# Output path: the residual goes to DRAM from the ring and the gated product is accumulated onto it by DMA

A Trainium2 kernel in raw Bass, reviewed for correctness before it was run.

## The reference

~~~python
import numpy as np
import jax
import jax.numpy as jnp
def _softmax(x, axis=-1):
    return jax.nn.softmax(x, axis=axis)
def _gelu(x):
    return jax.nn.gelu(x, approximate=True)
def _silu(x):
    return jax.nn.silu(x)
def _sigmoid(x):
    return jax.nn.sigmoid(x)
def _layernorm(x, axis=-1, eps=1e-05):
    m = jnp.mean(x, axis=axis, keepdims=True)
    v = jnp.var(x, axis=axis, keepdims=True)
    return (x - m) / jnp.sqrt(v + eps)
def _scatter_add(tgt, idx, src, axis=0):
    return tgt.at[idx].add(src)
def _segment_sum(src, seg, n):
    return jax.ops.segment_sum(src, seg, n)
kernel_name = 'mk_xattn_ffn_d1_seqx_r2_5da952'
def setup_inputs(seed: int=0):
    np.random.seed(seed)
    _w = jnp.asarray
    def _rec_inputs():
        import jax
        import jax.numpy as jnp
        _rk = jax.random.key(seed)
        x = -0.0003929 + 0.9999 * jax.random.normal(jax.random.fold_in(_rk, 1), (16, 512, 512), jnp.float32)
        _lenS = 512 - jax.random.randint(jax.random.fold_in(_rk, 7), (16,), 0, max(1, 512 // 4) + 1, jnp.int32)
        _lenS2 = 512 - jax.random.randint(jax.random.fold_in(_rk, 8), (16,), 0, max(1, 512 // 4) + 1, jnp.int32)
        _ctx_2048P = jax.random.normal(jax.random.fold_in(_rk, 11), (16, 16, 1024), jnp.float32)
        _ctx_2048c = jax.random.dirichlet(jax.random.fold_in(_rk, 511), 0.3 * jnp.ones((16,), jnp.float32), (16, 512))
        _ctx_2048t = jnp.einsum('bsk,bkd->bsd', _ctx_2048c, _ctx_2048P)
        _ctx_2048t = _ctx_2048t * jax.lax.rsqrt(jnp.mean(jnp.square(_ctx_2048t)) + 1e-12) * 0.953939
        ctx_2048 = 4.13588e-05 + 0.999923 * (_ctx_2048t + 0.3 * jax.random.normal(jax.random.fold_in(_rk, 611), (16, 512, 1024), jnp.float32))
        _validS = jnp.arange(512)[None, :] < _lenS[:, None]
        _validS2 = jnp.arange(512)[None, :] < _lenS2[:, None]
        _causal = jnp.tril(jnp.ones((512, 512), dtype=bool))
        mask_BxS2_if0 = jnp.where(jnp.ones((16, 512), dtype=bool), 4, 0).astype(jnp.int32)
        return (x, ctx_2048, mask_BxS2_if0)
    x, ctx_2048, mask_BxS2_if0 = _rec_inputs()
    def _L0_xattn_setup():
        import jax, jax.numpy as jnp
        import numpy as np
        B, L, P = (4, 2048, 512)
        D_MODEL = 512
        D_GLOBAL = 1024
        HEADDIM = 32
        EPSILON = 0.001
        RMS_EPS = 1e-05
        def rmsnorm(x, g, eps=RMS_EPS):
            var = jnp.mean(jnp.square(x), axis=-1, keepdims=True)
            return x * jax.lax.rsqrt(var + eps) * g
        def _hnet_depool(h, h_patch_full, patch_lens):
            h_patch = h_patch_full[..., :D_MODEL]
            bsz, plen = (h_patch.shape[0], h_patch.shape[1])
            seqlen = h.shape[1]
            logp = jnp.full((bsz, plen), -EPSILON, dtype=jnp.float32)
            bidx = jnp.cumsum(patch_lens, axis=1) - 1
            boundary_mask = jnp.zeros((bsz, seqlen), dtype=jnp.int32)
            boundary_mask = boundary_mask.at[jnp.arange(bsz)[:, None], bidx].set(1)
            dt = (-jnp.log(-jnp.expm1(logp))).astype(h_patch.dtype)
            x = h_patch / dt[..., None]
            n_heads = D_MODEL // HEADDIM
            A = -jnp.ones((n_heads,), dtype=jnp.float32)
            bcoef = jnp.exp(logp).astype(h_patch.dtype)
            x4 = x.reshape(bsz, plen, n_heads, HEADDIM)
            a = jnp.exp(dt[:, :, None] * A[None, None, :])
            u = (dt * bcoef)[:, :, None, None] * x4
            a_b = jnp.broadcast_to(a[..., None], u.shape)
            def comb(lft, rgt):
                aL, uL = lft
                aR, uR = rgt
                return (aL * aR, uL * aR + uR)
            _, s = jax.lax.associative_scan(comb, (a_b, u), axis=1)
            depool = s.reshape(bsz, plen, D_MODEL)
            plug = jnp.clip(jnp.cumsum(boundary_mask, axis=1) - 1, 0, plen - 1)
            depool_out = depool[jnp.arange(bsz)[:, None], plug]
            return depool_out + h
        key = jax.random.key(seed)
        k1, k2, k3, k4 = jax.random.split(key, 4)
        embeds = jax.random.normal(k1, (B, L, D_MODEL), dtype=jnp.float32)
        patch_embeds = jax.random.normal(k2, (B, P, D_GLOBAL), dtype=jnp.float32)
        patch_lens = jnp.full((B, P), L // P, dtype=jnp.int64)
        W_in = jax.random.normal(k3, (D_MODEL, D_MODEL), dtype=jnp.float32) * 0.02
        b_in = jnp.zeros((D_MODEL,), dtype=jnp.float32)
        g_res = jnp.ones((D_MODEL,), dtype=jnp.float32)
        g_init = jnp.ones((D_GLOBAL,), dtype=jnp.float32)
        return {'embeds': embeds, 'patch_embeds': patch_embeds, 'patch_lens': patch_lens, 'W_in': W_in, 'b_in': b_in, 'g_res': g_res, 'g_init': g_init}
    _L0_xattn_all = _L0_xattn_setup()
    _L0_xattn_in = {k: v for k, v in _L0_xattn_all.items() if k in ('W_in', 'b_in', 'g_res', 'g_init')}
    del _L0_xattn_all
    def _L0_ffn_setup():
        import jax, jax.numpy as jnp
        import numpy as np
        DIM = 512
        def _reference_tuple_inner(x, W_r, W_k, W_v, mu_r, mu_k):
            B, T, C = x.shape
            x_prev = jnp.concatenate([jnp.zeros((B, 1, C), x.dtype), x[:, :-1, :]], axis=1)
            xr = mu_r * x + (1.0 - mu_r) * x_prev
            xk = mu_k * x + (1.0 - mu_k) * x_prev
            r = jax.nn.sigmoid(jnp.einsum('btc,dc->btd', xr, W_r))
            k = jnp.einsum('btc,dc->btd', xk, W_k)
            k_act = jnp.square(jax.nn.relu(k))
            out = r * jnp.einsum('btc,dc->btd', k_act, W_v)
            new_state = x[:, -1, :]
            return (out, new_state)
        key = jax.random.key(seed)
        ks = jax.random.split(key, 6)
        B, T, C = (8, 1024, DIM)
        x = jax.random.normal(ks[0], (B, T, C), dtype=jnp.float32)
        s = 1.0 / np.sqrt(C)
        W_r = jax.random.uniform(ks[1], (C, C), jnp.float32, -s, s)
        W_k = jax.random.uniform(ks[2], (C, C), jnp.float32, -s, s)
        W_v = jax.random.uniform(ks[3], (C, C), jnp.float32, -s, s)
        mu_r = jax.random.uniform(ks[4], (C,), jnp.float32)
        mu_k = jax.random.uniform(ks[5], (C,), jnp.float32)
        return {'x': x, 'W_r': W_r, 'W_k': W_k, 'W_v': W_v, 'mu_r': mu_r, 'mu_k': mu_k}
    _L0_ffn_all = _L0_ffn_setup()
    _L0_ffn_in = {k: v for k, v in _L0_ffn_all.items() if k in ('W_r', 'W_k', 'W_v', 'mu_r', 'mu_k')}
    del _L0_ffn_all
    return {'x': x, 'ctx_2048': ctx_2048, 'mask_BxS2_if0': mask_BxS2_if0, 'L0_xattn_W_in': _L0_xattn_in['W_in'], 'L0_xattn_b_in': _L0_xattn_in['b_in'], 'L0_xattn_g_res': _L0_xattn_in['g_res'], 'L0_xattn_g_init': _L0_xattn_in['g_init'], 'L0_ffn_W_r': _L0_ffn_in['W_r'], 'L0_ffn_W_k': _L0_ffn_in['W_k'], 'L0_ffn_W_v': _L0_ffn_in['W_v'], 'L0_ffn_mu_r': _L0_ffn_in['mu_r'], 'L0_ffn_mu_k': _L0_ffn_in['mu_k']}
def reference(x, ctx_2048, mask_BxS2_if0, L0_xattn_W_in, L0_xattn_b_in, L0_xattn_g_res, L0_xattn_g_init, L0_ffn_W_r, L0_ffn_W_k, L0_ffn_W_v, L0_ffn_mu_r, L0_ffn_mu_k):
    import jax
    import jax.numpy as jnp
    def _L0_xattn_ref(embeds, patch_embeds, patch_lens, W_in, b_in, g_res, g_init):
        import jax, jax.numpy as jnp
        import numpy as np
        B, L, P = (4, 2048, 512)
        D_MODEL = 512
        D_GLOBAL = 1024
        HEADDIM = 32
        EPSILON = 0.001
        RMS_EPS = 1e-05
        def rmsnorm(x, g, eps=RMS_EPS):
            var = jnp.mean(jnp.square(x), axis=-1, keepdims=True)
            return x * jax.lax.rsqrt(var + eps) * g
        def _hnet_depool(h, h_patch_full, patch_lens):
            h_patch = h_patch_full[..., :D_MODEL]
            bsz, plen = (h_patch.shape[0], h_patch.shape[1])
            seqlen = h.shape[1]
            logp = jnp.full((bsz, plen), -EPSILON, dtype=jnp.float32)
            bidx = jnp.cumsum(patch_lens, axis=1) - 1
            boundary_mask = jnp.zeros((bsz, seqlen), dtype=jnp.int32)
            boundary_mask = boundary_mask.at[jnp.arange(bsz)[:, None], bidx].set(1)
            dt = (-jnp.log(-jnp.expm1(logp))).astype(h_patch.dtype)
            x = h_patch / dt[..., None]
            n_heads = D_MODEL // HEADDIM
            A = -jnp.ones((n_heads,), dtype=jnp.float32)
            bcoef = jnp.exp(logp).astype(h_patch.dtype)
            x4 = x.reshape(bsz, plen, n_heads, HEADDIM)
            a = jnp.exp(dt[:, :, None] * A[None, None, :])
            u = (dt * bcoef)[:, :, None, None] * x4
            a_b = jnp.broadcast_to(a[..., None], u.shape)
            def comb(lft, rgt):
                aL, uL = lft
                aR, uR = rgt
                return (aL * aR, uL * aR + uR)
            _, s = jax.lax.associative_scan(comb, (a_b, u), axis=1)
            depool = s.reshape(bsz, plen, D_MODEL)
            plug = jnp.clip(jnp.cumsum(boundary_mask, axis=1) - 1, 0, plen - 1)
            depool_out = depool[jnp.arange(bsz)[:, None], plug]
            return depool_out + h
        h = rmsnorm(embeds, g_res)
        h = jnp.einsum('bld,ed->ble', h, W_in) + b_in
        h_patch = rmsnorm(patch_embeds, g_init)
        return _hnet_depool(h, h_patch, patch_lens)
    def _L0_ffn_ref(x, W_r, W_k, W_v, mu_r, mu_k):
        import jax, jax.numpy as jnp
        import numpy as np
        DIM = 512
        def _reference_tuple_inner(x, W_r, W_k, W_v, mu_r, mu_k):
            B, T, C = x.shape
            x_prev = jnp.concatenate([jnp.zeros((B, 1, C), x.dtype), x[:, :-1, :]], axis=1)
            xr = mu_r * x + (1.0 - mu_r) * x_prev
            xk = mu_k * x + (1.0 - mu_k) * x_prev
            r = jax.nn.sigmoid(jnp.einsum('btc,dc->btd', xr, W_r))
            k = jnp.einsum('btc,dc->btd', xk, W_k)
            k_act = jnp.square(jax.nn.relu(k))
            out = r * jnp.einsum('btc,dc->btd', k_act, W_v)
            new_state = x[:, -1, :]
            return (out, new_state)
        return _reference_tuple_inner(x, W_r, W_k, W_v, mu_r, mu_k)[0]
    x = x + _L0_xattn_ref(_layernorm(x, axis=-1), ctx_2048, mask_BxS2_if0, L0_xattn_W_in, L0_xattn_b_in, L0_xattn_g_res, L0_xattn_g_init)
    x = x + _L0_ffn_ref(_layernorm(x, axis=-1), L0_ffn_W_r, L0_ffn_W_k, L0_ffn_W_v, L0_ffn_mu_r, L0_ffn_mu_k)
    return x
_drawn_inputs = setup_inputs
def setup_inputs(seed=0):
    import zlib
    import numpy as np
    out = dict(_drawn_inputs(seed))
    spreads = {'L0_xattn_b_in': (0.0, 0.1), 'L0_xattn_g_res': (1.0, 0.2), 'L0_xattn_g_init': (1.0, 0.2)}
    factors = {'L0_ffn_W_r': 3.705, 'L0_ffn_mu_r': 8.0}
    for name, (base, spread) in spreads.items():
        noise = np.random.default_rng([zlib.crc32(name.encode()), seed]).standard_normal(out[name].shape)
        drawn = base * np.exp(spread * noise) if base else spread * noise
        out[name] = jnp.asarray(drawn.astype(out[name].dtype))
    for name, factor in factors.items():
        out[name] = (out[name] * factor).astype(out[name].dtype)
    return out
~~~

## The kernel before

This version passed the check below.

Parts that the change does not touch are left out, as marked.

~~~python
import math
from contextlib import ExitStack
import numpy as np
import concourse.bass as bass
from concourse import mybir
F32 = mybir.dt.float32
F32R = mybir.dt.float32r
BF16 = mybir.dt.bfloat16
I32 = mybir.dt.int32
U32 = mybir.dt.uint32
ALU = mybir.AluOpType
ACT = mybir.ActivationFunctionType
P = 128
LN_EPS = 1e-5
RMS_EPS = 1e-5
EPSILON = 0.001
RING = 3
class Batch:
    def __init__(self, q, off):
        self.q, self.off = q + off // RING if isinstance(q, int) else q, off
        if isinstance(q, int):
            self.off = off % RING
        self.fixed = isinstance(q, int)
        self.slot = off % RING
    def number(self):
        return self.q * RING + self.off
    def plus(self, n):
# ... lines 28 to 30 left out
    def exists(self, count):
        return not self.fixed or 0 <= self.number() < count
def reached(eng, semaphore, batch, per_batch, done):
    value = batch.number() * per_batch + done
    if isinstance(value, int) and value <= 0:
        return
    eng.wait_ge(semaphore, value)
def hold(eng, passed):
    eng.sem_inc(passed, 1)
def batches(eng, iteration, count):
    rounds = (count - 4) // RING
    for n in range(-1, 1):
        iteration(Batch(0, n))
    with eng.Fori(0, rounds) as q:
        for off in range(1, RING + 1):
            iteration(Batch(q, off))
    for n in range(rounds * RING + 1, count):
        iteration(Batch(0, n))
def decay_powers():
    one = np.float32(1.0)
    dt = np.float32(-math.log(-math.expm1(float(np.float32(-EPSILON)))))
    a = np.float32(math.exp(-float(dt)))
    powers = [one]
    while powers[-1] * a > np.finfo(np.float32).tiny:
        powers.append(powers[-1] * a)
    return [float(p) for p in powers]
def build(nc, x, x_turned, ctx, patch_lens, w_in, b_in, g_res, g_init, w_r, w_k, w_v, mu_r, mu_k, out):
    B, S, D = x.shape
    DG = ctx.shape[2]
    C = D // P
    T = S // P
    H16, W32 = 16, 32
    LAST = B - 1
    SCAN = 3
    assert D == 512 and S == 512 and DG == 2 * D and B == 16 and H16 * W32 == S
    powers = decay_powers()
    input_gain = math.exp(-EPSILON)
    with ExitStack() as stack:
        def sb(name, shape, dt=F32):
            return stack.enter_context(nc.sbuf_tensor(name, shape, dt))
        def sem(name):
            return stack.enter_context(nc.semaphore(name))
        def sems(names):
            return [sem(name) for name in names.split()]
        bank = [stack.enter_context(nc.psum_tensor(f"bank{i}", [P, 512], F32)) for i in range(8)]
        mask_rows = nc.dram_tensor("mask_rows", [B, S], F32, kind="Internal").ap()
        s_rows = nc.dram_tensor("s_rows", [S, D], F32, kind="Internal").ap()
        wt_hi = [sb(f"w{n}_hi", [P, C, D], F32R) for n in "irkv"]
        wt_lo = [sb(f"w{n}_lo", [P, C, D], F32R) for n in "irkv"]
        WIN, WR, WK, WV = range(4)
        ring = [sb(f"ring{i}", [P, T, D]) for i in range(RING)]
        xt = sb("xt", [P, C, S])
        xt_hi, xt_lo = sb("xt_hi", [P, C, S], F32R), sb("xt_lo", [P, C, S], F32R)
        normed = sb("normed", [P, T, D])
        turned = sb("turned", [P, C, S + 1])
        xk_hi, xk_lo = sb("xk_hi", [P, C, S], F32R), sb("xk_lo", [P, C, S], F32R)
        xr_hi, xr_lo = sb("xr_hi", [P, C, S], F32R), sb("xr_lo", [P, C, S], F32R)
        gate = sb("gate", [P, T, D])
        scratch = sb("scratch", [P, 4, S])
        ctx_rows = sb("ctx_rows", [P, DG])
        u = sb("u", [P, D])
        u_hi, u_lo = sb("u_hi", [P, D], F32R), sb("u_lo", [P, D], F32R)
        scanned, far_scanned = sb("scanned", [P, D]), sb("far_scanned", [P, D])
        bias = sb("bias", [P, D])
        g_ctx = sb("g_ctx", [P, D])
        ident = sb("ident", [P, P])
        average = sb("average", [P, P])
        decay = sb("decay", [P, 2, P])
        decay_hi, decay_lo = sb("decay_hi", [P, 2, P], F32R), sb("decay_lo", [P, 2, P], F32R)
        mus = sb("mus", [P, 4, C])
        g_cols = sb("g_cols", [P, C])
        count_i = sb("count_i", [P, W32], I32)
        half = sb("half", [P, T])
        bn_a, mv_a, rs_a = (sb(f"{n}_a", [P, T, k]) for n, k in (("bn", 6), ("mv", 2), ("rs", 1)))
        v_a = sb("v_a", [P, RING, T])
        bn_b, mv_b, v_b, rs_b = (sb(f"{n}_b", [P, T, k]) for n, k in (("bn", 6), ("mv", 2), ("v", 1), ("rs", 1)))
        bn_c, mv_c, v_c, rs_c = (sb(f"{n}_c", [P, k]) for n, k in (("bn", 12), ("mv", 2), ("v", 2), ("rs", 1)))
        far_table = sb("far_table", [1, 2 * B], I32)
        far_f = sb("far_f", [1, 3, B])
        index_i = sb("index_i", [P, 3, T * B], I32)
        patch_of, patch_now = sb("patch_of", [P, B, T], U32), sb("patch_now", [P, T], U32)
        lens = [normed[0:B, 0:2, :].rearrange("p a b -> p (a b)").bitcast(I32),
                normed[0:B, 2:4, :].rearrange("p a b -> p (a b)").bitcast(I32)]
        index_f, index_s = u[0:B, :], far_scanned[0:B, :]
        mask = normed[0:H16, 0, :]
        mask_b, ones_b, sums_b, plug_b = (far_scanned[0:B, :], normed[0:B, 1, :], normed[0:B, 2, :], normed[0:B, 3, :])
        low_hot = scratch[:, 0:2, :].rearrange("p a b -> p (a b)").bitcast(BF16).rearrange("p (n w) -> p n w", w=W32)
        high_hot = scratch[:, 2, :].bitcast(BF16).rearrange("p (n h) -> p n h", h=H16)
        def f32(ap):
            return ap.bitcast(F32)
        staged = [gate, turned[:, :, 1:S + 1], ring[2], gate]
        lens_loaded, bias_loaded, g_ctx_loaded, mus_loaded, g_loaded = sems("lens_loaded bias_loaded g_ctx_loaded mus_loaded g_loaded")
        w_loaded = [sem(f"w_loaded{i}") for i in range(4)]
        x_loaded = [sem(f"x_loaded{i}") for i in range(RING)]
        xt_loaded, ctx_loaded = sems("xt_loaded ctx_loaded")
        half_ready, ident_ready, average_ready, counts_ready, decay_ready, decay_hi_ready, decay_lo_ready = sems(
            "half_ready ident_ready average_ready counts_ready decay_ready decay_hi_ready decay_lo_ready")
        zero_ready, ones_ready, zeros_ready, s_zeroed, g_ready, mus_ready = sems("zero_ready ones_ready zeros_ready s_zeroed g_ready mus_ready")
        pad_ready, plug_step, index_turned, hots_ready, mask_counted, mask_copied, mask_stored, mask_loaded = sems(
            "pad_ready plug_step index_turned hots_ready mask_counted mask_copied mask_stored mask_loaded")
        plug_turned, patches_ready, table_ready = sems("plug_turned patches_ready table_ready")
        g_applied, w_averaged, w_centred = sems("g_applied w_averaged w_centred")
        w_hi_ready, w_lo_ready = ([sem(f"w{n}_{part}_ready") for n in "irkv"] for part in ("hi", "lo"))
        bn_a_done, mv_a_done, v_a_done, rs_a_done, first_half_read = sems("bn_a_done mv_a_done v_a_done rs_a_done first_half_read")
        xt_hi_ready, xt_lo_ready, proj_done, x2_ready = sems("xt_hi_ready xt_lo_ready proj_done x2_ready")
        bn_c_done, mv_c_done, ms_c_done, v_c_done, rs_c_done = sems("bn_c_done mv_c_done ms_c_done v_c_done rs_c_done")
        u_ready, u_hi_ready, u_lo_ready, s_done, s_copied, s_stored, patch_picked, dep_added = sems(
            "u_ready u_hi_ready u_lo_ready s_done s_copied s_stored patch_picked dep_added")
        far_loaded, far_bn, far_mv, far_ms, far_v, far_rs, far_u, far_u_hi, far_u_lo = sems(
            "far_loaded far_bn far_mv far_ms far_v far_rs far_u far_u_hi far_u_lo")
        far_carried, far_s, far_copied, far_stored, far_over = sems("far_carried far_s far_copied far_stored far_over")
        bn_b_done, mv_b_done, v_b_done, rs_b_done, yn_ready, yn_turned, yt_ready = sems(
            "bn_b_done mv_b_done v_b_done rs_b_done yn_ready yn_turned yt_ready")
        carried, mixed, mix_hi_ready, mix_lo_ready = sems("carried mixed mix_hi_ready mix_lo_ready")
        r_done, gate_ready, k_done, relu_ready, square_ready, ka_hi_ready, ka_lo_ready = sems(
            "r_done gate_ready k_done relu_ready square_ready ka_hi_ready ka_lo_ready")
        v_done, gated, out_ready = sems("v_done gated out_ready")
        stored = [sem(f"stored{t}") for t in range(T)]
        dve_passed, pool_passed = sems("dve_passed pool_passed")
        def tile(t):
            return slice(t * P, (t + 1) * P)
        def is_first(b, n=0):
            return b.fixed and b.number() == n
        def is_last(b):
            return b.fixed and b.number() == LAST
        def ka(b):
            return (xt_hi, xt_lo) if is_last(b) else (xr_hi, xr_lo)
        def scan_bank(b):
            return bank[4 + SCAN if is_first(b, 1) else SCAN]
        def first_bank(b, t):
            return bank[4 + t if is_first(b) else t]
        def mix_row(b, i):
            return (1 - i // C if is_last(b) else i // C), i % C
        x_rows = x.rearrange("b (t p) d -> b p t d", p=P)
        xt_rows = x_turned.rearrange("b (c p) s -> b p c s", p=P)
        out_rows = out.rearrange("b (t p) d -> b p t d", p=P)
        def far_count(eng, b):
            n = b.number()
            return (eng.value_load(far_table[0:1, bass.ds(n, 1)], min_val=0, max_val=1),
                    eng.value_load(far_table[0:1, bass.ds(n + B, 1)], min_val=0, max_val=B - 1))
        SHIFTS = [1 << k for k in range(S.bit_length() - 1)]
        PAD = S // 2
        INDEX_STEP = len(SHIFTS) + 4
        PLUG_STEP = INDEX_STEP + 3 + 2
        block = stack.enter_context(nc.Block())
        @block.sync
        def _(sp):
            def load_w(w, rows):
                sp.dma_start(staged[w][:, :, :], rows.rearrange("(c p) d -> p c d", p=P)).then_inc(w_loaded[w], 16)
            def load_x(b):
                sp.dma_start(ring[b.slot][:, :, :], x_rows[b.number()]).then_inc(x_loaded[b.slot], 16)
            def load_xt(b):
                sp.dma_start(xt[:, :, :], xt_rows[b.number()]).then_inc(xt_loaded, 16)
            def load_ctx(b):
                sp.dma_start(ctx_rows[:, :], ctx[b.number(), 0:P, :]).then_inc(ctx_loaded, 16)
            sp.dma_start(lens[0][:, PAD:PAD + S], patch_lens).then_inc(lens_loaded, 16)
            load_w(WIN, w_in)
            load_xt(Batch(0, 0))
            load_ctx(Batch(0, 0))
            load_x(Batch(0, 0))
            load_w(WR, w_r)
            sp.wait_ge(mask_copied, 1)
            sp.dma_start(mask_rows.rearrange("b (h w) -> h b w", w=W32),
                         mask.rearrange("h (b w) -> h b w", w=W32)).then_inc(mask_stored, 16)
            sp.wait_ge(mask_stored, 16)
            sp.dma_start(mask_b, mask_rows).then_inc(mask_loaded, 16)
            reached(sp, xt_lo_ready, Batch(0, 0), 2, 2)
            load_xt(Batch(0, 1))
            reached(sp, s_stored, Batch(0, 0), 16, 16)
            load_x(Batch(0, 1))
            reached(sp, far_over, Batch(0, 0), 1, 1)
            load_ctx(Batch(0, 1))
            reached(sp, dep_added, Batch(0, 0), T * 16, T * 16)
            load_w(WK, w_k)
            sp.wait_ge(w_lo_ready[WIN], C)
            load_w(WV, w_v)
            def iteration(b):
                new = b.plus(2)
                if new.exists(B) and not is_first(new, 1):
                    reached(sp, xt_lo_ready, new.plus(-1), 2, 2)
                    load_xt(new)
                    reached(sp, out_ready, b.plus(-1), T, T)
                    if is_first(new, 2):
                        sp.wait_ge(w_lo_ready[WK], C)
                    load_x(new)
                    reached(sp, far_over, new.plus(-1), 1, 1)
                    load_ctx(new)
                if b.exists(B):
                    for t in range(T):
                        reached(sp, out_ready, b, T, t + 1)
                        sp.dma_start(out_rows[b.number(), :, t, :], gate[:, t, :]).then_inc(stored[t], 16)
            batches(sp, iteration, B)
            for t in range(T):
                sp.wait_ge(stored[t], 16 * B)
        @block.gpsimd
        def _(pool):
            nc.gpsimd.memset(scanned[:, :], 0.0).then_inc(zeros_ready, 1)
            for n in range(2):
                nc.gpsimd.memset(lens[n][:, 0:PAD], 0).then_inc(pad_ready, 1)
            nc.gpsimd.memset(half[:, :], -0.5).then_inc(half_ready, 1)
            nc.gpsimd.memset(average[:, :], 1.0 / D).then_inc(average_ready, 1)
            nc.gpsimd.memset(ident[:, :], 0.0).then_inc(ident_ready, 1)
            pool.wait_ge(ident_ready, 1)
            nc.gpsimd.affine_select(out=ident[:, :], in_=ident[:, :], compare_op=ALU.not_equal, fill=1.0, base=0,
                                    pattern=[[-1, P]], channel_multiplier=1).then_inc(ident_ready, 1)
            nc.gpsimd.iota(count_i[:, :], pattern=[[1, W32]], base=0, channel_multiplier=0).then_inc(counts_ready, 1)
            def make_decay():
                nc.gpsimd.memset(decay[:, :, :], 0.0).then_inc(decay_ready, 1)
                steps = 1
                for k, value in enumerate(powers):
                    for which, base in ((0, 0), (1, P)):
                        pool.wait_ge(decay_ready, max(steps - 1, 1))
                        nc.gpsimd.affine_select(out=decay[:, which, :], in_=decay[:, which, :],
                                                compare_op=ALU.not_equal, fill=value, base=base - k,
                                                pattern=[[1, P]], channel_multiplier=-1).then_inc(decay_ready, 1)
                        steps += 1
            def weight_lo(w, first=0, last=C):
                for c in range(first, last):
                    pool.wait_ge(w_hi_ready[w], c + 1)
                    nc.gpsimd.tensor_tensor(wt_lo[w][:, c, :], staged[w][:, c, :], f32(wt_hi[w][:, c, :]),
                                            ALU.subtract).then_inc(w_lo_ready[w], 1)
            def x_lo(b, n):
                reached(pool, xt_lo_ready, b, 2, n)
                reached(pool, xt_hi_ready, b, 2, n + 1)
                nc.gpsimd.tensor_tensor(xt_lo[:, 2 * n:2 * n + 2, :], xt[:, 2 * n:2 * n + 2, :],
                                        f32(xt_hi[:, 2 * n:2 * n + 2, :]), ALU.subtract).then_inc(xt_lo_ready, 1)
            def root_a(b):
                reached(pool, v_a_done, b, 1, 1)
                reached(pool, x2_ready, b.plus(-1), T, T)
                nc.gpsimd.tensor_tensor(rs_a[:, :, 0], v_a[:, b.slot, :], half[:, :], ALU.pow).then_inc(rs_a_done, 1)
            def root_b(b):
                reached(pool, v_b_done, b, 1, 1)
                reached(pool, yn_ready, b.plus(-1), T, T)
                nc.gpsimd.tensor_tensor(rs_b[:, :, 0], v_b[:, :, 0], half[:, :], ALU.pow).then_inc(rs_b_done, 1)
            def root_c(b):
                reached(pool, v_c_done, b, 1, 1)
                reached(pool, u_ready, b.plus(-1), 1, 1)
                nc.gpsimd.tensor_tensor(rs_c[:, :], v_c[:, 1:2], half[:, 0:1], ALU.pow).then_inc(rs_c_done, 1)
            def far(b):
                n = far_count(pool, b)
                with pool.If(n[0] > 0):
                    for c in range(1, T):
                        done = n[1] * (T - 1) + c
                        if c == 1:
                            reached(pool, u_ready, b, 1, 1)
                        else:
                            pool.wait_ge(far_u, done - 1)
                        hold(pool, pool_passed)
                        pool.dma_start(ctx_rows[:, :], ctx[b.number(), c * P:(c + 1) * P, :]).then_inc(far_loaded, 16)
                        pool.wait_ge(far_v, done)
                        nc.gpsimd.tensor_tensor(rs_c[:, :], v_c[:, 1:2], half[:, 0:1], ALU.pow).then_inc(far_rs, 1)
                        pool.wait_ge(far_copied, done)
                        hold(pool, pool_passed)
                        pool.dma_start(s_rows[c * P:(c + 1) * P, :],
                                       far_scanned[:, :]).then_inc(far_stored, 16)
                        pool.wait_ge(far_stored, done * 16)
                        hold(pool, pool_passed)
            def add_patches(b):
                if not is_first(b):
                    reached(pool, dep_added, b.plus(-1), T * 16, T * 16)
                nc.gpsimd.tensor_copy(patch_now[:, :], patch_of[:, bass.ds(b.number(), 1), :].rearrange("p a t -> p (a t)")
                                      ).then_inc(patch_picked, 1)
                reached(pool, bn_a_done, b, T, T)
                reached(pool, s_stored, b, 16, 16)
                reached(pool, patch_picked, b, 1, 1)
                hold(pool, pool_passed)
                for t in range(T):
                    pool.indirect_dma_start(ring[b.slot][:, t, :], None, s_rows[:, :],
                                            bass.IndirectOffsetOnAxis(ap=patch_now[:, t:t + 1], axis=0),
                                            compute_op=ALU.add).then_inc(dep_added, 16)
            def add_out(b, t):
                reached(pool, gated, b, T, t + 1)
                nc.gpsimd.tensor_tensor(gate[:, t, :], gate[:, t, :], ring[b.slot][:, t, :], ALU.add).then_inc(out_ready, 1)
            def iteration(b):
                nxt, new = b.plus(1), b.plus(2)
                if nxt.exists(B):
                    root_b(nxt)
                if is_first(b):
                    root_c(new)
                    root_a(new)
                elif new.exists(B) and not is_first(new, 1):
                    root_a(new)
                    root_c(new)
                if b.exists(B):
                    add_out(b, 0)
                    add_out(b, 1)
                if new.exists(B):
                    far(new)
                    add_patches(new)
                if is_first(nxt):
                    root_a(new)
                    weight_lo(WK)
                    weight_lo(WV)
                if b.exists(B):
                    add_out(b, 2)
                    add_out(b, 3)
            make_decay()
            pool.wait_ge(plug_step, INDEX_STEP)
            nc.gpsimd.memset(ones_b, 1.0).then_inc(ones_ready, 1)
            x_lo(Batch(0, 0), 0)
            pool.wait_ge(half_ready, 1)
            root_c(Batch(0, 0))
            x_lo(Batch(0, 0), 1)
            weight_lo(WIN)
            pool.wait_ge(table_ready, 2)
            pool.wait_ge(patches_ready, 1)
            pool.wait_ge(s_zeroed, 16 * (T - 1))
            far(Batch(0, 0))
            add_patches(Batch(0, 0))
            root_a(Batch(0, 0))
            weight_lo(WR, 0, C // 2)
            root_c(Batch(0, 1))
            x_lo(Batch(0, 1), 1)
            weight_lo(WR, C // 2, C)
            batches(pool, iteration, B)
        @block.tensor
        def _(pe):
            def product(where, lhs_hi, lhs_lo, rhs_hi, rhs_lo, start, stop):
                nc.tensor.matmul(where, lhs_hi, rhs_hi, start=start, stop=False)
                nc.tensor.matmul(where, lhs_hi, rhs_lo, start=False, stop=False)
                return nc.tensor.matmul(where, lhs_lo, rhs_hi, start=False, stop=stop)
            def project_tile(b, t, c):
                last = product(first_bank(b, t)[:, :], xt_hi[:, c, tile(t)], xt_lo[:, c, tile(t)],
                               wt_hi[WIN][:, c, :], wt_lo[WIN][:, c, :], c == 0, c == C - 1)
                if c == C - 1:
                    last.then_inc(proj_done, 1)
                elif is_first(b) and c == C // 2 - 1 and t == T - 1:
                    last.then_inc(first_half_read, 1)
            def project(b):
                for t in range(T):
                    reached(pe, yt_ready, b.plus(-1), T, t + 1)
                    if t == 0:
                        reached(pe, xt_lo_ready, b, 2, 2)
                    for c in range(C):
                        project_tile(b, t, c)
            def scan(b):
                reached(pe, u_lo_ready, b, 1, 1)
                product(scan_bank(b)[:, :], decay_hi[:, 0, :], decay_lo[:, 0, :], u_hi[:, :], u_lo[:, :],
                        True, True).then_inc(s_done, 1)
            def far(b):
                n = far_count(pe, b)
                with pe.If(n[0] > 0):
                    for c in range(1, T):
                        done = n[1] * (T - 1) + c
                        if c > 1:
                            pe.wait_ge(far_copied, done - 1)
                        else:
                            reached(pe, s_copied, b, 1, 1)
                        product(scan_bank(b)[:, :], decay_hi[:, 1, :], decay_lo[:, 1, :], u_hi[:, :], u_lo[:, :],
                                True, False).then_inc(far_carried, 1)
                        pe.wait_ge(far_u_lo, done)
                        product(scan_bank(b)[:, :], decay_hi[:, 0, :], decay_lo[:, 0, :], u_hi[:, :], u_lo[:, :],
                                False, True).then_inc(far_s, 1)
            def gate_product(b):
                order = [(t, c) for t in range(T) for c in range(C)]
                if is_first(b):
                    order = [(t, c) for c in range(C) for t in range(T)]
                for t, c in order:
                    if c == 0:
                        reached(pe, gated, b.plus(-1), T, t + 1)
                    if t == 0:
                        reached(pe, mix_lo_ready, b, 2 * C, c + 1 + (C if is_last(b) else 0))
                        if is_first(b):
                            pe.wait_ge(w_lo_ready[WR], C)
                    last = product(bank[4 + t][:, :], xr_hi[:, c, tile(t)], xr_lo[:, c, tile(t)],
                                   wt_hi[WR][:, c, :], wt_lo[WR][:, c, :], c == 0, c == C - 1)
                    if c == C - 1:
                        last.then_inc(r_done, 1)
            def key_product(b):
                for m in range(C):
                    if is_first(b):
                        pe.wait_ge(w_lo_ready[WK], C)
                    if is_last(b):
                        reached(pe, yt_ready, b, T, T)
                    else:
                        reached(pe, x2_ready, b.plus(1), T, m + 1)
                    for c in range(C):
                        if m == 0:
                            reached(pe, mix_lo_ready, b, 2 * C, c + 1 + (0 if is_last(b) else C))
                        last = product(bank[m][:, :], wt_hi[WK][:, c, tile(m)], wt_lo[WK][:, c, tile(m)],
                                       xk_hi[:, c, :], xk_lo[:, c, :], c == 0, c == C - 1)
                    last.then_inc(k_done, 1)
            def value_product(b, t, first, last):
# ... lines 414 to 423 left out
                if last == C:
                    done.then_inc(v_done, 1)
            def turn(b):
                for t in range(T):
                    reached(pe, yn_ready, b, T, t + 1)
                    if b.plus(-1).exists(B):
                        reached(pe, relu_ready, b.plus(-1), C, t + 1)
# ... lines 431 to 466 left out
            def first_steps(b):
                reached(pe, far_over, b.plus(-1), 1, 1)
                for c in range(C):
                    reached(pe, xt_lo_ready, b, 2, c // 2 + 1)
                    for t in range(T - 1):
                        project_tile(b, t, c)
                reached(pe, x2_ready, b.plus(-1), T, T)
                scan(b)
                far(b)
# ... lines 476 to 516 left out
        def _(act):
# ... lines 518 to 548 left out
            def mix_hi(b, first, last):
                for i in range(first, last):
# ... lines 551 to 562 left out
                    if which == 0 and c == 0:
                        reached(act, v_done, b.plus(-1), T, T)
                    copy((xr_hi, xk_hi)[which][:, c, :], scratch[:, 2 + i % 2, :]).then_inc(mix_hi_ready, 1)
            def gates(b):
                for t in range(T):
                    reached(act, r_done, b, T, t + 1)
                    reached(act, stored[t], b, 16, 0)
                    if is_first(b):
                        act.wait_ge(w_lo_ready[WV], C)
                    nc.scalar.activation(gate[:, t, :], bank[4 + t][:, :], ACT.Sigmoid).then_inc(gate_ready, 1)
            def squares(b):
                for m in range(C):
# ... lines 575 to 656 left out
        def _(dve):
# ... lines 658 to 667 left out
            def scan_out(b):
                reached(dve, s_done, b, 1, 1)
                reached(dve, s_stored, b, 16, 0)
                nc.vector.tensor_tensor(scanned[:, :], scan_bank(b)[:, :], bias[:, :], ALU.add).then_inc(s_copied, 1)
            def x_lo(b, n):
                reached(dve, xt_hi_ready, b, 2, n + 1)
                low(xt_lo[:, 2 * n:2 * n + 2, :], xt[:, 2 * n:2 * n + 2, :],
                    f32(xt_hi[:, 2 * n:2 * n + 2, :])).then_inc(xt_lo_ready, 1)
            def statistics_a(b, t):
                dve.wait_ge(x_loaded[b.slot], (b.round() + 1) * 16)
                nc.vector.bn_stats(bn_a[:, t, :], ring[b.slot][:, t, :]).then_inc(bn_a_done, 1)
            def stats_a(b, first=0):
                for t in range(first, T):
# ... lines 681 to 685 left out
                reached(dve, mv_a_done, b, T, T)
                nc.vector.tensor_scalar(v_a[:, b.slot, :], mv_a[:, :, 1], 1.0 + RMS_EPS, RMS_EPS * LN_EPS,
                                        ALU.mult, ALU.add).then_inc(v_a_done, 1)
            def stats_c(b):
                reached(dve, ctx_loaded, b, 16, 16)
# ... lines 691 to 696 left out
                nc.vector.scalar_tensor_tensor(v_c[:, 0:1], mv_c[:, 0:1], mv_c[:, 0:1], mv_c[:, 1:2],
                                               ALU.mult, ALU.add).then_inc(ms_c_done, 1)
                reached(dve, ms_c_done, b, 1, 1)
                nc.vector.tensor_scalar(v_c[:, 1:2], v_c[:, 0:1], RMS_EPS, None, ALU.add).then_inc(v_c_done, 1)
            def scan_input(b):
                reached(dve, rs_c_done, b, 1, 1)
# ... lines 703 to 705 left out
            def far(b):
                n = far_count(dve, b)
                with dve.If(n[0] > 0):
                    for c in range(1, T):
# ... lines 710 to 717 left out
                        nc.vector.scalar_tensor_tensor(v_c[:, 0:1], mv_c[:, 0:1], mv_c[:, 0:1], mv_c[:, 1:2],
                                                       ALU.mult, ALU.add).then_inc(far_ms, 1)
                        dve.wait_ge(far_ms, done)
                        nc.vector.tensor_scalar(v_c[:, 1:2], v_c[:, 0:1], RMS_EPS, None, ALU.add).then_inc(far_v, 1)
                        dve.wait_ge(far_rs, done)
                        nc.vector.scalar_tensor_tensor(u[:, :], ctx_rows[:, 0:D], rs_c[:, :], g_ctx[:, :],
# ... lines 724 to 732 left out
                        nc.vector.tensor_tensor(far_scanned[:, :], scan_bank(b)[:, :], bias[:, :],
                                                ALU.add).then_inc(far_copied, 1)
                    dve.wait_ge(far_copied, n[1] * (T - 1) + T - 1)
                    hold(dve, dve_passed)
            def mix(b, i):
                which, c = mix_row(b, i)
                reached(dve, carried, b, 2 * C, i + 1)
                nc.vector.scalar_tensor_tensor(scratch[:, 2 + i % 2, :], turned[:, c, 1:S + 1],
                                               mus[:, which, c:c + 1], scratch[:, i % 2, :],
                                               ALU.mult, ALU.add).then_inc(mixed, 1)
            def mix_low(b, i):
                which, c = mix_row(b, i)
# ... lines 745 to 759 left out
            def add_x(b, t):
                reached(dve, proj_done, b, T, t + 1)
                if t == 0:
                    reached(dve, dep_added, b, T * 16, T * 16)
                    reached(dve, rs_a_done, b, 1, 1)
                nc.vector.scalar_tensor_tensor(ring[b.slot][:, t, :], first_bank(b, t)[:, :], rs_a[:, t, :],
                                               ring[b.slot][:, t, :], ALU.mult, ALU.add).then_inc(x2_ready, 1)
            def stats_b(b):
                for t in range(T):
                    reached(dve, x2_ready, b, T, t + 1)
                    nc.vector.bn_stats(bn_b[:, t, :], ring[b.slot][:, t, :]).then_inc(bn_b_done, 1)
                reached(dve, bn_b_done, b, T, T)
                hold(dve, dve_passed)
                for t in range(T):
                    nc.vector.bn_aggr(mv_b[:, t, :], bn_b[:, t, :]).then_inc(mv_b_done, 1)
                reached(dve, mv_b_done, b, T, T)
                nc.vector.tensor_scalar(v_b[:, :, 0], mv_b[:, :, 1], LN_EPS, None, ALU.add).then_inc(v_b_done, 1)
            def norm_b(b):
                reached(dve, rs_b_done, b, 1, 1)
                reached(dve, yn_turned, b.plus(-1), T, T)
                for t in range(T):
                    nc.vector.tensor_scalar(normed[:, t, :], ring[b.slot][:, t, :], mv_b[:, t, 0:1], rs_b[:, t, :],
                                            ALU.subtract, ALU.mult).then_inc(yn_ready, 1)
            def gating(b, t):
                reached(dve, v_done, b, T, t + 1)
                reached(dve, gate_ready, b, T, t + 1)
                nc.vector.tensor_tensor(gate[:, t, :], bank[4 + t][:, :], gate[:, t, :], ALU.mult).then_inc(gated, 1)
            def ka_low(b, m):
                ka_hi, ka_lo = ka(b)
# ... lines 789 to 870 left out
            for shift in SHIFTS:
                step(nc.vector.tensor_tensor(there[:, PAD:PAD + S], here[:, PAD:PAD + S],
                                             here[:, PAD - shift:PAD + S - shift], ALU.add))
                here, there = there, here
            step(nc.vector.tensor_scalar(index_f, here[:, PAD:PAD + S], -1.0, None, ALU.add))
            step(nc.vector.tensor_scalar(index_s, index_f, 0.0, float(S), ALU.is_lt, ALU.mult))
            step(nc.vector.tensor_tensor(index_s, index_f, index_s, ALU.add))
            step(nc.vector.tensor_scalar(index_f, index_s, -1.0, float(2 * S - 1), ALU.max, ALU.min))
            assert steps[0] == INDEX_STEP
# ... lines 880 to 908 left out
            dve.wait_ge(ones_ready, 1)
            step(nc.vector.tensor_tensor_scan(sums_b, ones_b, mask_b, 0.0, ALU.mult, ALU.add))
            step(nc.vector.tensor_scalar(plug_b, sums_b, -1.0, 0.0, ALU.add, ALU.max))
            assert steps[0] == PLUG_STEP
            statistics_a(Batch(0, 0), 0)
# ... lines 914 to 916 left out
            step(nc.vector.tensor_scalar(far_f[:, 0, :], bank[1][0:1, 0:B], float(P), None, ALU.is_ge))
            step(nc.vector.tensor_tensor_scan(far_f[:, 1, :], ones_b[0:1, 0:B], far_f[:, 0, :], 0.0, ALU.mult, ALU.add))
            step(nc.vector.tensor_tensor(far_f[:, 2, :], far_f[:, 1, :], far_f[:, 0, :], ALU.subtract))
            nc.vector.tensor_copy(far_table[:, 0:B], far_f[:, 0, :]).then_inc(table_ready, 1)
# ... lines 921 to 925 left out
            dve.wait_ge(mus_loaded, 32)
            nc.vector.tensor_scalar(mus[:, 2:4, :], mus[:, 0:2, :], -1.0, 1.0, ALU.mult, ALU.add).then_inc(mus_ready, 1)
            dve.wait_ge(mus_ready, 1)
            dve.wait_ge(zero_ready, 1)
# ... lines 930 to 934 left out
_INS = ["x", "ctx_2048", "mask_BxS2_if0", "L0_xattn_W_in", "L0_xattn_b_in", "L0_xattn_g_res", "L0_xattn_g_init",
        "L0_ffn_W_r", "L0_ffn_W_k", "L0_ffn_W_v", "L0_ffn_mu_r", "L0_ffn_mu_k"]
_TURNED = {"L0_xattn_W_in", "L0_ffn_W_r", "L0_ffn_W_k", "L0_ffn_W_v"}
# ... lines 938 to 945 left out
def kernel(**inputs):
# ... lines 947 to 950 left out
    args = [nc.dram_tensor(name, a.shape, mybir.dt.from_np(a.dtype), kind="ExternalInput").ap()
            for name, a in arrays.items()]
    args.append(nc.dram_tensor("out_0", arrays["in_x"].shape, F32, kind="ExternalOutput").ap())
# ... lines 954 to 957 left out
~~~

## The change

The last addition of each batch moves off the Pool engine's compute path. The sync engine stores the finished residual `ring[b.slot]` to `out` as one large DMA as soon as `x2_ready` says it is complete. Pool then adds each gated tile onto those rows with an accumulating DMA. This removes four Pool tensor additions per batch and frees a ring slot once the residual is stored and normalised, without waiting for the gate and value products.

~~~diff
--- before.py
+++ after.py
@@ -143,9 +143,9 @@
             "bn_b_done mv_b_done v_b_done rs_b_done yn_ready yn_turned yt_ready")
         carried, mixed, mix_hi_ready, mix_lo_ready = sems("carried mixed mix_hi_ready mix_lo_ready")
         r_done, gate_ready, k_done, relu_ready, square_ready, ka_hi_ready, ka_lo_ready = sems(
             "r_done gate_ready k_done relu_ready square_ready ka_hi_ready ka_lo_ready")
-        v_done, gated, out_ready = sems("v_done gated out_ready")
+        v_done, gated, x2_stored = sems("v_done gated x2_stored")
         stored = [sem(f"stored{t}") for t in range(T)]
         dve_passed, pool_passed = sems("dve_passed pool_passed")
         def tile(t):
             return slice(t * P, (t + 1) * P)
@@ -208,19 +208,20 @@
                 new = b.plus(2)
                 if new.exists(B) and not is_first(new, 1):
                     reached(sp, xt_lo_ready, new.plus(-1), 2, 2)
                     load_xt(new)
-                    reached(sp, out_ready, b.plus(-1), T, T)
+                    reached(sp, x2_stored, b.plus(-1), 16, 16)
+                    reached(sp, yn_ready, b.plus(-1), T, T)
                     if is_first(new, 2):
                         sp.wait_ge(w_lo_ready[WK], C)
                     load_x(new)
                     reached(sp, far_over, new.plus(-1), 1, 1)
                     load_ctx(new)
                 if b.exists(B):
-                    for t in range(T):
-                        reached(sp, out_ready, b, T, t + 1)
-                        sp.dma_start(out_rows[b.number(), :, t, :], gate[:, t, :]).then_inc(stored[t], 16)
+                    reached(sp, x2_ready, b, T, T)
+                    sp.dma_start(out_rows[b.number()], ring[b.slot][:, :, :]).then_inc(x2_stored, 16)
             batches(sp, iteration, B)
+            sp.wait_ge(x2_stored, 16 * B)
             for t in range(T):
                 sp.wait_ge(stored[t], 16 * B)
         @block.gpsimd
         def _(pool):
@@ -298,10 +299,12 @@
                     pool.indirect_dma_start(ring[b.slot][:, t, :], None, s_rows[:, :],
                                             bass.IndirectOffsetOnAxis(ap=patch_now[:, t:t + 1], axis=0),
                                             compute_op=ALU.add).then_inc(dep_added, 16)
             def add_out(b, t):
+                if t == 0:
+                    reached(pool, x2_stored, b, 16, 16)
                 reached(pool, gated, b, T, t + 1)
-                nc.gpsimd.tensor_tensor(gate[:, t, :], gate[:, t, :], ring[b.slot][:, t, :], ALU.add).then_inc(out_ready, 1)
+                pool.dma_start(out_rows[b.number(), :, t, :], gate[:, t, :], accum_op=ALU.add).then_inc(stored[t], 16)
             def iteration(b):
                 nxt, new = b.plus(1), b.plus(2)
                 if nxt.exists(B):
                     root_b(nxt)
~~~

## The check

The check is the build for the chip, then a run in the instruction-level simulator with its race detector on. The run must end, and the outputs must be finite and agree with the reference within bounds. The ways it can end:

A. it passes
B. a data race: two accesses to the same memory (SBUF, PSUM or DRAM) that nothing orders, a PSUM bank conflict among them
C. a semaphore race: a wait that different increments can meet, or an increment or clear that is not ordered with a wait and can change what the wait sees
D. deadlock or hang: instructions wait on each other for ever, whether the build finds the cycle, the simulator stops, or the run times out
E. NaN or inf turns up in an output or on the way
F. wrong values: finite, but they differ from the reference by more than the check allows
G. a read of memory that was never written or still holds another tile's data, or an access out of bounds
H. the build refuses the kernel: no space, an operand or instruction that the hardware rules do not allow, or a check of the builder such as low-precision accumulation
I. the chip stops the program with an error

## The review, before the run

**Ring slots.** `load_x(new)` overwrites the slot of batch b-1, since RING is 3.
- The remaining readers are the x2 store, `stats_b` and `norm_b`.
- `reached(sp, x2_stored, b.plus(-1), 16, 16)` covers the store. `reached(sp, yn_ready, b.plus(-1), T, T)` covers `norm_b`, and `stats_b` through the `bn_b_done`, `mv_b_done`, `v_b_done`, `rs_b_done` chain.
- The Pool read of the ring is gone. Safe.

**x2 store source.** `reached(sp, x2_ready, b, T, T)` follows all four `add_x` writes, and later work on that slot only reads it until the reload. Safe.

**Gate tile.** DVE writes it and increments `gated`. Pool waits for `T*b + t + 1` before the accumulating DMA. ACT overwrites it only after `reached(act, stored[t], b, 16, 0)`, which now counts accumulate completions. At most one DMA per `stored[t]` is in flight. Safe.

**DRAM rows.** The accumulate for batch b must follow the plain store of the same rows. Only `reached(pool, x2_stored, b, 16, 16)` at t == 0 orders them, and tiles 1 to 3 follow in Pool order. Everything rests on `x2_stored >= 16*(b+1)` meaning that store b has landed.

**Counts on `x2_stored`.** Each of 16 batches adds 16, and the final wait is 256. The totals match. The question is whether two stores can be in flight together.
- For b from 1 to 13, batch b+2 exists, so iteration b waits for store b-1 before issuing store b. Stores 0 to 13 are serialised.
- At b = 14, `new` is 16 and `new.exists(B)` is false. The wait for store 13 sits inside that branch and is skipped. Store 14 needs only `x2_ready` at 60.
- At b = 15 the same holds, and no SP wait covers store 14.

**Another path from store 13 to store 14?** Its other waiter is Pool's `add_out(13, 0)`.
- `x2_ready(14)` needs `dep_added(14)` and `rs_a_done(14)`. Both come from Pool iteration 12, which has waited only for store 12.
- It also needs `proj_done(14)`. The visible `project` waits only for `yt_ready(13)` and `xt_lo_ready(14)`.
- `key_product(13)` itself waits for `x2_ready(14)`, so the additions of batch 14 precede the gating of 13. Pool's wait for store 13 cannot order them.

Store 15 comes after Pool's wait for store 13, because `add_patches(15)` follows `add_out(13, 0)` in Pool. It is not ordered after store 14.

Pool's wait for 224 on batch 13 can therefore be met partly by increments of store 14, and the wait for 240 partly by those of store 15. The Trainium skill's page "DMA: Bandwidth & Descriptors" describes this fault: a DMA completes as up to 16 separate increments, completion is not FIFO per issuing engine, and two in-flight DMAs need two semaphores. In the kernel, `x_loaded` per slot and `stored` per tile follow that rule. In simulated time store 13 probably lands long before store 14 is issued, so values would likely be right. A detector that works from ordering should still object.

**Deadlock.** SP reaches store b after `far_over(b+1)`, whose Pool part ran in iteration b-1, and after `x2_ready(b)`. Neither needs `add_out(b)`. No cycle found.

**Build.** The same skill page ties accumulation during DMA to GpSimd, and Pool issues it. The visible code has no remaining use of `out_ready`.

**Pool waits.** Other visible Pool DMAs have `hold(pool, pool_passed)` between wait and DMA, and the new one has none. The wait still precedes the DMA in Pool order, so this is a lesser doubt.

**Numerics.** The same two fp32 terms are added once. Safe.

Least trusted: the single `x2_stored` semaphore in the last three batches.

A 23%, B 14%, C 50%, D 3%, E 1%, F 2%, G 1%, H 5%, I 1%.

Forecast: C

## The result

The version failed with a semaphore race.

~~~text
SemaphoreRace: Pool (I-1194) waits for semaphore $205 x2_stored >= 224, which can be met by SP (I-206) (incremented it to 224) and also by SP (I-208) (incremented it to 240): on hardware the wait may pass after either.
~~~

## The repair

A later version passed the same check. Against the failing version:

~~~diff
--- before.py
+++ after.py
@@ -138,19 +138,20 @@
             "u_ready u_hi_ready u_lo_ready s_done s_copied s_stored patch_picked dep_added")
         far_loaded, far_bn, far_mv, far_ms, far_v, far_rs, far_u, far_u_hi, far_u_lo = sems(
             "far_loaded far_bn far_mv far_ms far_v far_rs far_u far_u_hi far_u_lo")
         far_carried, far_s, far_copied, far_stored, far_over = sems("far_carried far_s far_copied far_stored far_over")
         bn_b_done, mv_b_done, v_b_done, rs_b_done, yn_ready, yn_turned, yt_ready = sems(
             "bn_b_done mv_b_done v_b_done rs_b_done yn_ready yn_turned yt_ready")
         carried, mixed, mix_hi_ready, mix_lo_ready = sems("carried mixed mix_hi_ready mix_lo_ready")
         r_done, gate_ready, k_done, relu_ready, square_ready, ka_hi_ready, ka_lo_ready = sems(
             "r_done gate_ready k_done relu_ready square_ready ka_hi_ready ka_lo_ready")
-        v_done, gated, x2_stored = sems("v_done gated x2_stored")
+        v_done, gated = sems("v_done gated")
+        x2_stored = [sem(f"x2_stored{i}") for i in range(RING)]
         stored = [sem(f"stored{t}") for t in range(T)]
         dve_passed, pool_passed = sems("dve_passed pool_passed")
         def tile(t):
             return slice(t * P, (t + 1) * P)
         def is_first(b, n=0):
             return b.fixed and b.number() == n
         def is_last(b):
             return b.fixed and b.number() == LAST
         def ka(b):
@@ -203,30 +204,32 @@
             reached(sp, dep_added, Batch(0, 0), T * 16, T * 16)
             load_w(WK, w_k)
             sp.wait_ge(w_lo_ready[WIN], C)
             load_w(WV, w_v)
             def iteration(b):
                 new = b.plus(2)
                 if new.exists(B) and not is_first(new, 1):
                     reached(sp, xt_lo_ready, new.plus(-1), 2, 2)
                     load_xt(new)
-                    reached(sp, x2_stored, b.plus(-1), 16, 16)
+                    if b.plus(-1).exists(B):
+                        sp.wait_ge(x2_stored[new.slot], new.round() * 16)
                     reached(sp, yn_ready, b.plus(-1), T, T)
                     if is_first(new, 2):
                         sp.wait_ge(w_lo_ready[WK], C)
                     load_x(new)
                     reached(sp, far_over, new.plus(-1), 1, 1)
                     load_ctx(new)
                 if b.exists(B):
                     reached(sp, x2_ready, b, T, T)
-                    sp.dma_start(out_rows[b.number()], ring[b.slot][:, :, :]).then_inc(x2_stored, 16)
+                    sp.dma_start(out_rows[b.number()], ring[b.slot][:, :, :]).then_inc(x2_stored[b.slot], 16)
             batches(sp, iteration, B)
-            sp.wait_ge(x2_stored, 16 * B)
+            for n in range(RING):
+                sp.wait_ge(x2_stored[n], 16 * len(range(n, B, RING)))
             for t in range(T):
                 sp.wait_ge(stored[t], 16 * B)
         @block.gpsimd
         def _(pool):
             nc.gpsimd.memset(scanned[:, :], 0.0).then_inc(zeros_ready, 1)
             for n in range(2):
                 nc.gpsimd.memset(lens[n][:, 0:PAD], 0).then_inc(pad_ready, 1)
             nc.gpsimd.memset(half[:, :], -0.5).then_inc(half_ready, 1)
             nc.gpsimd.memset(average[:, :], 1.0 / D).then_inc(average_ready, 1)
@@ -295,19 +298,19 @@
                 reached(pool, s_stored, b, 16, 16)
                 reached(pool, patch_picked, b, 1, 1)
                 hold(pool, pool_passed)
                 for t in range(T):
                     pool.indirect_dma_start(ring[b.slot][:, t, :], None, s_rows[:, :],
                                             bass.IndirectOffsetOnAxis(ap=patch_now[:, t:t + 1], axis=0),
                                             compute_op=ALU.add).then_inc(dep_added, 16)
             def add_out(b, t):
                 if t == 0:
-                    reached(pool, x2_stored, b, 16, 16)
+                    pool.wait_ge(x2_stored[b.slot], (b.round() + 1) * 16)
                 reached(pool, gated, b, T, t + 1)
                 pool.dma_start(out_rows[b.number(), :, t, :], gate[:, t, :], accum_op=ALU.add).then_inc(stored[t], 16)
             def iteration(b):
                 nxt, new = b.plus(1), b.plus(2)
                 if nxt.exists(B):
                     root_b(nxt)
                 if is_first(b):
                     root_c(new)
                     root_a(new)
~~~

## Why

The fault is one semaphore, `x2_stored`, shared by stores that can be in flight together near the end of the run.

`batches` counts out for B = 16 as follows. `rounds` is (16 - 4) // 3 = 4. Batches -1 and 0 come first, the `Fori` covers 1 to 12, and 13, 14 and 15 are unrolled at the end. Each residual store adds 16, so store 13 brings the count to 224 and store 14 to 240.

Until store 13, SP serialises its stores. `reached(sp, x2_stored, b.plus(-1), 16, 16)` runs in iteration b before store b is issued. That line sits under `if new.exists(B) and not is_first(new, 1):`, because it guards the ring reload. In iteration 13, `new` is 15, so SP waits for 208 (store 12) and issues store 13. In iteration 14, `new` is 16 and does not exist, so the whole branch is skipped. Store 14 then needs only `reached(sp, x2_ready, b, T, T)`, which says nothing about store 13.

The waiter is Pool's `add_out(13, 0)`, whose line `reached(pool, x2_stored, b, 16, 16)` asks for 16 * 13 + 16 = 224. Pool cannot hold store 14 back with it. Earlier in the same Pool iteration, `root_a(15)` waits for `x2_ready` of batch 14, the very condition SP needs for store 14. So by the time Pool reaches the wait for 224, store 14 is free to go.

The 16 increments of each of these stores arrive one by one from separate engines. With 208 already on the semaphore, 15 increments from store 13 and one from store 14 also make 224. The wait can then pass while one engine's part of store 13 has not landed. The tool names this pair: `incremented it to 224` and `incremented it to 240`.

By the same count, Pool's wait for 240 (batch 14) could be met partly by store 15. The message reports only the wait for 224, so whether the checker would report the other too is not settled.

The repair makes one semaphore per ring slot. These lines remove the fault:
- `x2_stored = [sem(f"x2_stored{i}") for i in range(RING)]`
- the store's `.then_inc(x2_stored[b.slot], 16)`
- Pool's `pool.wait_ge(x2_stored[b.slot], (b.round() + 1) * 16)`

Batches 13, 14 and 15 now use slots 1, 2 and 0, so store 14 cannot add to the count that Pool reads for batch 13.

Within one slot, stores b and b + 3 remain ordered. SP's `sp.wait_ge(x2_stored[new.slot], new.round() * 16)` waits for store b before the slot is reloaded, and the reload precedes store b + 3. Every store that has a successor on its slot also has a reload, so the skipped branch no longer matters. This cures the race; it does not merely hide it.

The rest follows from the split. The final loop waits for 6, 5 and 5 stores, 96, 80 and 80. The guard `if b.plus(-1).exists(B):` replaces the skipping of non-positive values that `reached` did, for iteration 0. Moving `sp.wait_ge(x2_stored, 16 * B)` into a loop removes no race, since 256 needs every increment.

The evidence does not settle whether the simulated values were wrong.

## On a chip

Yes, it could do harm: the Trainium skill's page "DMA: Bandwidth & Descriptors" reports stale data on trn2 when two DMAs in flight shared a semaphore, and says that a plain DMA's write which lands between an accumulate's read and its write of the same bytes is lost. Here Pool's accumulate could start before store 13 has fully landed, and some rows of `out` could then lose the residual, or the gated product if the store lands after the accumulate. How often the timing would allow it is not shown by any run.

## The review in hindsight

The review forecast the right letter and named the exact wait. The step that decided it was asking what orders each pair of successive stores, and seeing at b = 14 that `new.exists(B)` is false: "The wait for store 13 sits inside that branch and is skipped." It then looked for another path from store 13 to store 14 and found none, which turned a suspicion into "Pool's wait for 224 on batch 13 can therefore be met partly by increments of store 14".

A more direct closing was at hand. Pool's own `root_a(15)` waits for `x2_ready` of batch 14 before `add_out(13, 0)`, so Pool cannot reach the wait for 224 until store 14 is permitted. The review argued through `key_product(13)` instead, which is also sound.

The side doubt about the missing `hold` before the accumulating DMA came to nothing: the repaired version passes without one. The remark that values "would likely be right" is confirmed by no run.

## What to carry to other kernels

When a DMA's completion semaphore is shared over loop trips and a wait needs only the increments of the trips so far, check that each trip's DMAs wait for those of the trip before on every trip, including the last ones where prefetch branches are skipped. A wait that sits inside a reload condition orders the reload, and does not order the next store on a trip where that condition is false. Unless every wait needs all the increments of the DMAs in flight, give each DMA that may be in flight its own semaphore, for example one per ring slot, because the 16 increments of two DMAs can mix, and check that each DMA on a slot still waits for the one before it on that slot. Where a plain store and an accumulate touch the same rows, check that the second waits for the full completion of the first.
